# Edge groups halved from four columns to two in the gather and window-sum phase, with semaphore and SBUF allocations rearranged to suit

A Trainium2 kernel in raw Bass, reviewed for correctness before it was run.

## The reference

~~~python
import numpy as np
import jax
import jax.numpy as jnp
def _softmax(x, axis=-1):
    return jax.nn.softmax(x, axis=axis)
def _gelu(x):
    return jax.nn.gelu(x, approximate=True)
def _silu(x):
    return jax.nn.silu(x)
def _sigmoid(x):
    return jax.nn.sigmoid(x)
def _layernorm(x, axis=-1, eps=1e-05):
    m = jnp.mean(x, axis=axis, keepdims=True)
    v = jnp.var(x, axis=axis, keepdims=True)
    return (x - m) / jnp.sqrt(v + eps)
def _scatter_add(tgt, idx, src, axis=0):
    return tgt.at[idx].add(src)
def _segment_sum(src, seg, n):
    return jax.ops.segment_sum(src, seg, n)
kernel_name = 'mk_gps_d1_gnn_r8_b7d7e5'
def setup_inputs(seed: int=0):
    np.random.seed(seed)
    _w = jnp.asarray
    def _rec_inputs():
        import jax
        import jax.numpy as jnp
        _gk = jax.random.key(seed)
        x = -0.0002117 + 1 * jax.random.normal(jax.random.fold_in(_gk, 1), (6250, 512), jnp.float32)
        src = jax.random.randint(jax.random.fold_in(_gk, 2), (100000,), 0, 6250, jnp.int32)
        dst = jnp.minimum((6250 * jax.random.uniform(jax.random.fold_in(_gk, 3), (100000,)) ** 2.0).astype(jnp.int32), 49999)
        _o = jnp.argsort(dst, stable=True)
        src = src[_o]
        dst = dst[_o]
        return (x, src, dst)
    x, src, dst = _rec_inputs()
    def _L0_gnn_setup():
        import jax, jax.numpy as jnp
        import numpy as np
        N_NODES = 6250
        EMBED_DIM = 512
        N_EDGES = 100000
        NEG_SLOPE = 0.01
        key = jax.random.key(seed)
        k1, k2, k3 = jax.random.split(key, 3)
        X = jax.random.normal(k1, (N_NODES, EMBED_DIM), dtype=jnp.float32)
        W = jax.random.normal(k2, (EMBED_DIM, EMBED_DIM), dtype=jnp.float32) / np.sqrt(EMBED_DIM)
        b = jnp.zeros((EMBED_DIM,), dtype=jnp.float32)
        edge_index = jax.random.randint(k3, (2, N_EDGES), 0, N_NODES, dtype=jnp.int32)
        return {'X': X, 'W': W, 'b': b, 'edge_index': edge_index}
    _L0_gnn_all = _L0_gnn_setup()
    _L0_gnn_in = {k: v for k, v in _L0_gnn_all.items() if k in ('W', 'b')}
    del _L0_gnn_all
    def _L0_mix_setup():
        import jax, jax.numpy as jnp
        import numpy as np
        NUM_HEADS = 16
        EPS = 1e-15
        key = jax.random.key(seed)
        k1, k2, k3, k4 = jax.random.split(key, 4)
        B, N, C = (4, 2048, 512)
        x = jax.random.normal(k1, (B, N, C), dtype=jnp.float32)
        qkv_weight = jax.random.normal(k2, (3 * C, C), dtype=jnp.float32) * 0.02
        proj_weight = jax.random.normal(k3, (C, C), dtype=jnp.float32) * 0.02
        proj_bias = jax.random.normal(k4, (C,), dtype=jnp.float32) * 0.02
        return {'x': x, 'qkv_weight': qkv_weight, 'proj_weight': proj_weight, 'proj_bias': proj_bias}
    _L0_mix_all = _L0_mix_setup()
    _L0_mix_in = {k: v for k, v in _L0_mix_all.items() if k in ('qkv_weight', 'proj_weight', 'proj_bias')}
    del _L0_mix_all
    def _L0_ffn_setup():
        import jax, jax.numpy as jnp
        import numpy as np
        D_MODEL = 512
        D_FF = 256
        NUM_EXPERTS = 8
        TOP_K = 2
        key = jax.random.key(seed)
        k_x, k_g, k_w1, k_w2 = jax.random.split(key, 4)
        x = jax.random.normal(k_x, (8, 512, D_MODEL), dtype=jnp.float32)
        Wg = jax.random.normal(k_g, (D_MODEL, NUM_EXPERTS), dtype=jnp.float32) * (1.0 / np.sqrt(D_MODEL))
        W1 = jax.random.normal(k_w1, (NUM_EXPERTS, D_MODEL, D_FF), dtype=jnp.float32) * (1.0 / np.sqrt(D_MODEL))
        W2 = jax.random.normal(k_w2, (NUM_EXPERTS, D_FF, D_MODEL), dtype=jnp.float32) * (1.0 / np.sqrt(D_FF))
        return {'x': x, 'Wg': Wg, 'W1': W1, 'W2': W2}
    _L0_ffn_all = _L0_ffn_setup()
    _L0_ffn_in = {k: v for k, v in _L0_ffn_all.items() if k in ('Wg', 'W1', 'W2')}
    del _L0_ffn_all
    return {'x': x, 'src': src, 'dst': dst, 'L0_gnn_W': _L0_gnn_in['W'], 'L0_gnn_b': _L0_gnn_in['b'], 'L0_mix_qkv_weight': _L0_mix_in['qkv_weight'], 'L0_mix_proj_weight': _L0_mix_in['proj_weight'], 'L0_mix_proj_bias': _L0_mix_in['proj_bias'], 'L0_ffn_Wg': _L0_ffn_in['Wg'], 'L0_ffn_W1': _L0_ffn_in['W1'], 'L0_ffn_W2': _L0_ffn_in['W2']}
def reference(x, src, dst, L0_gnn_W, L0_gnn_b, L0_mix_qkv_weight, L0_mix_proj_weight, L0_mix_proj_bias, L0_ffn_Wg, L0_ffn_W1, L0_ffn_W2):
    import jax
    import jax.numpy as jnp
    def _L0_gnn_ref(X, W, b, edge_index):
        import jax, jax.numpy as jnp
        import numpy as np
        N_NODES = 6250
        EMBED_DIM = 512
        N_EDGES = 100000
        NEG_SLOPE = 0.01
        N = X.shape[0]
        loop = jnp.arange(N, dtype=edge_index.dtype)
        src = jnp.concatenate([edge_index[0], loop])
        dst = jnp.concatenate([edge_index[1], loop])
        deg = jax.ops.segment_sum(jnp.ones_like(dst, dtype=X.dtype), dst, num_segments=N)
        dinv = jnp.where(deg > 0, jax.lax.rsqrt(deg), 0.0)
        norm = dinv[src] * dinv[dst]
        H = X @ W
        msgs = H[src] * norm[:, None]
        out = jax.ops.segment_sum(msgs, dst, num_segments=N) + b
        return jnp.where(out >= 0, out, NEG_SLOPE * out)
    def _L0_mix_ref(x, qkv_weight, proj_weight, proj_bias):
        import jax, jax.numpy as jnp
        import numpy as np
        NUM_HEADS = 16
        EPS = 1e-15
        B, N, C = x.shape
        H = NUM_HEADS
        D = C // H
        qkv = (x @ qkv_weight.T).reshape(B, N, 3, C)
        q = jax.nn.relu(qkv[:, :, 0]).reshape(B, N, H, D)
        k = jax.nn.relu(qkv[:, :, 1]).reshape(B, N, H, D)
        v = qkv[:, :, 2].reshape(B, N, H, D)
        qf = q.astype(jnp.float32)
        kf = k.astype(jnp.float32)
        vf = v.astype(jnp.float32)
        v_pad = jnp.concatenate([vf, jnp.ones_like(vf[..., :1])], axis=-1)
        vk = jnp.einsum('bnhc,bnhd->bhcd', v_pad, kf)
        vk_q = jnp.einsum('bnhd,bhcd->bnhc', qf, vk)
        proj_input = (vk_q[..., :-1] / (vk_q[..., -1:] + EPS)).astype(x.dtype).reshape(B, N, C)
        return proj_input @ proj_weight.T + proj_bias
    def _L0_ffn_ref(x, Wg, W1, W2):
        import jax, jax.numpy as jnp
        import numpy as np
        D_MODEL = 512
        D_FF = 256
        NUM_EXPERTS = 8
        TOP_K = 2
        B, S, D = x.shape
        E = Wg.shape[-1]
        router_logits = jnp.einsum('bsd,de->bse', x, Wg)
        top_logits, top_idx = jax.lax.top_k(router_logits, TOP_K)
        top_w = jax.nn.softmax(top_logits, axis=-1)
        combine = jnp.sum(jax.nn.one_hot(top_idx, E, dtype=x.dtype) * top_w[..., None], axis=-2)
        xt = x.reshape(B * S, D)
        cw = combine.reshape(B * S, E)
        out = jnp.zeros_like(xt)
        for e in range(E):
            h = jax.nn.silu(xt @ W1[e]) @ W2[e]
            out = out + cw[:, e:e + 1] * h
        return out.reshape(B, S, D)
    edge_index = jnp.stack([src, dst])
    xn = _layernorm(x, axis=-1)
    x = x + _L0_gnn_ref(xn, L0_gnn_W, L0_gnn_b, edge_index) + _L0_mix_ref(xn[None], L0_mix_qkv_weight, L0_mix_proj_weight, L0_mix_proj_bias)[0]
    x = x + _L0_ffn_ref(_layernorm(x, axis=-1)[None], L0_ffn_Wg, L0_ffn_W1, L0_ffn_W2)[0]
    return x
_drawn_inputs = setup_inputs
def setup_inputs(seed=0):
    import zlib
    import numpy as np
    out = dict(_drawn_inputs(seed))
    spreads = {'L0_gnn_b': (0.0, 0.1)}
    factors = {'L0_mix_qkv_weight': 2.813, 'L0_mix_proj_weight': 2.827}
    for name, (base, spread) in spreads.items():
        noise = np.random.default_rng([zlib.crc32(name.encode()), seed]).standard_normal(out[name].shape)
        drawn = base * np.exp(spread * noise) if base else spread * noise
        out[name] = jnp.asarray(drawn.astype(out[name].dtype))
    for name, factor in factors.items():
        out[name] = (out[name] * factor).astype(out[name].dtype)
    return out
~~~

## The kernel before

This version passed the check below.

Parts that the change does not touch are left out, as marked.

~~~python
from contextlib import ExitStack
import concourse.bass as bass
from concourse import mybir
F32 = mybir.dt.float32
F32R = mybir.dt.float32r
F16 = mybir.dt.float16
BF16 = mybir.dt.bfloat16
I32 = mybir.dt.int32
U32 = mybir.dt.uint32
ALU = mybir.AluOpType
ACT = mybir.ActivationFunctionType
AX_X = mybir.AxisListType.X
P = 128
N, D = 6250, 512
E = 100000
H, DH = 16, 32
NEXP, FF = 8, 256
C = D // P
NT = -(-N // P)
LAST = N - (NT - 1) * P
ET = 16 * NT
GE = 4
NG = ET // GE
GPT = NG // NT
BATCH = ET // NT
ROWT = 8
ER = ET // ROWT
EFULL = E // (ROWT * P)
EREST = E - EFULL * ROWT * P
PAD_DST = 8191
XPARTS = 7
EARLY = NT * 2 // 7
NWB = 3 * D // P
PAIRS = 2 * NT * P // (2 * P) + NEXP
CHUNK = 7
AHEAD = 4
REGION = 2 ** 13
LOWEST = -3.0e38
LN_EPS = 1e-5
DIV_EPS = 1e-15
SLOPE = 0.01
TABLE_SCALE = 1024.0
assert ET * P >= E and ER <= P and NT % 2 == 1 and GPT == 4 and EREST > 0 and NT % XPARTS == 0
assert NT % CHUNK == 0 and CHUNK % 2 == 1 and REGION >= NT * P + 2 * P
def node_tiles(eng, body):
    with eng.Fori(0, NT // 2) as j:
        body(2 * j, 0, j)
        body(2 * j + 1, 1, j)
    body(NT - 1, 0, NT // 2)
def some_node_tiles(eng, body, first, end):
    with eng.Fori(first, end) as j:
        body(2 * j, 0, j)
        body(2 * j + 1, 1, j)
def tile_pairs(eng, body):
    assert NT % 8 == 1
    with eng.Fori(0, NT // 8) as j:
        for b in range(4):
            body(4 * j + b, 2, b)
    body(NT // 2, 1, 0)
def node_tiles_ahead(eng, start, finish):
    start(0, 0)
    with eng.Fori(0, NT // 2) as j:
        start(2 * j + 1, 1)
        finish(2 * j, 0)
# ... lines 65 to 67 left out
def staggered(eng, *stages):
    most = max(ahead for ahead, _ in stages)
    turns = NT // 4 * 4 - 4
    def run(t, b):
        for ahead, body in stages:
            if not isinstance(t, int) or 0 <= t + ahead < NT:
                body(t + ahead, (b + ahead) % 4)
    assert NT % 4 == 1 and most <= 4
    for t in range(-most, 0):
        run(t, t % 4)
    with eng.Fori(0, turns // 4) as j:
        for b in range(4):
            run(4 * j + b, b)
# ... lines 81 to 84 left out
def turn(pe, out, rows, ident, chunks=C):
    for c in range(chunks):
        last = pe.transpose(out[:, c * P:(c + 1) * P], rows[:, c * P:(c + 1) * P], ident)
    return last
def product(pe, out, left, right, chunks=C, ready=None):
    for c in range(chunks):
        if ready:
# ... lines 92 to 95 left out
    return last
def mix(nc, sb_in, ps_in, sem, turns, settle, acc, stats, k_sum, kv, ident, ones, dinv_down, x, q_rows, x2_rows,
        w_gnn, b_gnn, w_proj, b_proj):
    scope = ExitStack()
    with scope:
# ... lines 101 to 133 left out
        with nc.Block() as block:
            @block.sync
            def _(sp):
# ... lines 137 to 146 left out
                def load_x(t, b):
                    sp.wait_ge(x2_set, t + 1)
                    r = rows_of(t)
                    sp.dma_start(x_rows[b][0:r, :], x[bass.ds(t * P, r), :]).then_inc(x_loaded[b], 16)
                def store(t, b):
                    sp.wait_ge(x2_set, t + 5)
                    sp.dma_start(x2_rows[bass.ds(t * P, P), :], acc[:, t, :]).then_inc(x2_stored, 16)
                staggered(sp, (4, load_q), (3, load_x), (0, store))
                sp.wait_ge(x2_stored, 16 * NT)
            @block.gpsimd
            def _(pool):
# ... lines 158 to 166 left out
                def add_bias(t, b):
                    pool.wait_ge(x_loaded[b], (t - b) * 4 + 16)
                    pool.tensor_tensor(x_rows[b][:, :], x_rows[b][:, :], b_proj_rows[:, :], ALU.add
                                       ).then_inc(x_biased, 1)
                def add_up(t, b):
                    pool.wait_ge(g_set, t + 2)
                    settle(pool)
                    pool.tensor_tensor(acc[:, t, :], x_rows[b][:, :], g[b % 2][:, :], ALU.add).then_inc(x2_set, 1)
                staggered(pool, (3, times_k), (2, add_bias), (0, add_up))
            @block.tensor
# ... lines 177 to 221 left out
            def _(dve):
# ... lines 223 to 274 left out
                def moments(t, b):
                    dve.wait_ge(x2_set, t + 5)
                    settle(dve)
                    dve.bn_stats(stats[:, t, :], acc[:, t, :]).then_inc(stats_set, 1)
                staggered(dve, (2, low_parts), (3, divide), (0, moments), (1, add_products))
                dve.wait_ge(stats_set, NT)
def route(nc, sb_in, keep, ps_in, sem, turns, settle, acc, stats, ident, w_gate, w1, w2, sorted_rows):
    place = keep("place", [P, NT, 2], I32)
    top_w = keep("top_w", [P, 2, NT], F32)
# ... lines 284 to 289 left out
    with scope:
# ... lines 291 to 335 left out
        with nc.Block() as block:
# ... lines 337 to 353 left out
            def _(pool):
                pool.memset(zeros[:, :], 0.0).then_inc(const_set, 1)
                pool.memset(minus_half[:, :], -0.5).then_inc(const_set, 1)
                pool.memset(ones_b[:, :], 1.0).then_inc(const_set, 1)
# ... lines 358 to 370 left out
                for t in range(NT):
# ... lines 372 to 374 left out
                    for n in (0, 1):
                        pool.indirect_dma_start(sorted_rows, bass.IndirectOffsetOnAxis(place[:, t, n:n + 1], 0),
                                                acc[:, t, :], None).then_inc(scattered, 16)
                pool.wait_ge(scattered, 16 * 2 * NT)
            @block.tensor
# ... lines 380 to 428 left out
            def _(act):
                act.sem_inc(x_copied, 2)
                act.sem_inc(acc_set, CHUNK)
                with act.Fori(0, NT // CHUNK) as k:
                    for n, b in enumerate(bank_of):
# ... lines 434 to 436 left out
                        act.copy(xn_t[n][:, :, :].rearrange("p c n -> p (c n)"), ps_x[b][:, :]).then_inc(x_copied, 1)
                        act.copy(acc[:, t, :], xn[n][:, :]).then_inc(acc_set, 1)
                        if n in (3, CHUNK - 1):
                            act.wait_ge(gated, t + CHUNK + 1)
# ... lines 441 to 448 left out
            def _(dve):
# ... lines 450 to 479 left out
                def run(k, steps, before, in_chunk):
# ... lines 481 to 483 left out
                    settle(dve)
                def pick(values, top, number, one_hot):
                    return [
                        lambda: dve.tensor_reduce(top[:, :], values[:, :, :], AX_X, ALU.max),
# ... lines 488 to 589 left out
def experts(nc, sb_in, ps_in, sem, turns, settle, ident, x2_rows, sorted_rows, expert_rows, place, top_w,
            bounds, pair_row, rest_count, zeros, raw, w1, w2, out):
    scope = ExitStack()
    with scope:
        sb, ps = sb_in(scope), ps_in(scope)
        FC = FF // P
# ... lines 596 to 621 left out
        with nc.Block() as block:
# ... lines 623 to 762 left out
            def _(dve):
# ... lines 764 to 794 left out
                dve.wait_ge(x2_loaded, 16 * NT)
                with dve.Fori(0, NT // 4) as j:
                    for b in range(4):
                        combine(4 * j + b, b)
                combine(NT - 1, 0)
def build(nc, x, src, dst, w_gnn, b_gnn, w_qkv, w_proj, b_proj, w_gate, w1, w2, out, stop=4):
    table = nc.dram_tensor("gather_table", [NT * P, 2 * D], F16, kind="Internal").ap()
    q_rows = nc.dram_tensor("q_rows", [NT * P, D], F32, kind="Internal").ap()
    x2_rows = nc.dram_tensor("x2_rows", [NT * P, D], F32, kind="Internal").ap()
    sorted_rows = nc.dram_tensor("sorted_rows", [NEXP * REGION, D], F32, kind="Internal").ap()
    expert_rows = nc.dram_tensor("expert_rows", [(PAIRS + 1) * 2 * P, D], F32, kind="Internal").ap()
    window_rows = nc.dram_tensor("window_rows", [2 * NG], I32, kind="Internal").ap()
    everything = ExitStack()
    with everything:
        def sem(name):
            return everything.enter_context(nc.semaphore(name))
        def sb_in(scope):
            return lambda name, shape, dt: scope.enter_context(nc.sbuf_tensor(name, shape, dt))
        def ps_in(scope):
            return lambda name, shape: scope.enter_context(nc.psum_tensor(name, shape, F32))
        keep = sb_in(everything)
        ident = keep("ident", [P, P], F32)
        ones = keep("ones", [P, P], F32)
        mean = keep("mean", [P, NT], F32)
        rstd = keep("rstd", [P, NT], F32)
        dinv_down = keep("dinv_down", [P, NT], F32)
        real_row = keep("real_row", [P, 1], F32)
        acc_scope = everything.enter_context(ExitStack())
        acc = sb_in(acc_scope)("acc", [P, NT, D], F32)
        x2_stats = sb_in(acc_scope)("x2_stats", [P, NT, 6], F32)
        kv_scope = ExitStack()
        k_sum = sb_in(kv_scope)("k_sum", [P, D], F32)
        v = sb_in(kv_scope)("v", [P, D], F32)
        edge_scope = ExitStack()
        sb = sb_in(edge_scope)
        src_col = sb("src_col", [P, ET], I32)
        dst_col = sb("dst_col", [P, ET], F32)
        windows = sb("windows", [1, 2, NG], I32)
        tile_start = sb("tile_start", [P, NT], F32)
        iota = sb("iota", [P, P], BF16)
        w_t = [sb(f"w_qkv_t{n}", [P, C, 3 * D], F32R) for n in ("hi", "lo")]
        scope = ExitStack()
        with scope:
            sb, ps = sb_in(scope), ps_in(scope)
            edge_rows = [sb(f"{n}_rows", [P, ROWT * P], I32) for n in ("src", "dst")]
            edge_rows_f = [sb(f"{n}_rows_f", [P, ROWT * P], F32) for n in ("src", "dst")]
            w_ends = sb("window_ends", [P, 2, 2], F32)
            w_ends_i = sb("window_ends_i", [P, 2, 2], I32)
            w_tile_i = sb("window_tiles_i", [P, 2, 2], I32)
            w_clamped = sb("window_tiles", [P, 2, 2], I32)
            dst_i = sb("dst_i", [P, ET], I32)
            hi_i = sb("dst_tile_i", [P, ET], I32)
            dst_tile = sb("dst_tile", [P, ET], BF16)
            dst_in_tile = sb("dst_in_tile", [P, ET], BF16)
            number = sb("number", [P, P, BATCH], BF16)
            one_hot_lo = [r[:, :].bitcast(BF16).rearrange("p (n e) -> p n e", e=BATCH) for r in edge_rows]
            one_hot_hi = [sb(f"one_hot_hi{b}", [P, NT, BATCH], BF16) for b in (0, 1)]
            zeros = sb("zeros_b", [P, P], BF16)
            degree = sb("degree", [P, NT], F32)
            dinv_up = sb("dinv_up", [P, NT], F32)
            w_plain = [sb(f"w_plain{b}", [P, C, P], F32) for b in (0, 1)]
            stats = sb("stats", [P, NT, 6], F32)
            dinv, row_scale, var_eps, mean_sum, mean_gap, square_sum, gap_square, square_mean, minus_half = (
                sb(n, [P, NT], F32) for n in ("dinv", "row_scale", "var_eps", "mean_sum", "mean_gap",
                                              "square_sum", "gap_square", "square_mean", "minus_half"))
            parts = [r[:, :].bitcast(F16).rearrange("p (t a d) -> p t a d", t=2, a=2)
                     for r in edge_rows_f + edge_rows]
            w_rows = [sb(f"w_rows{b}", [P, D], F32) for b in (0, 1)]
            turned = [ps(f"turned{b}", [P, 512]) for b in (0, 1)]
            ps_deg = ps("ps_deg", [P, 512])
            per = NT // XPARTS
            edges_loaded = [sem("src_loaded"), sem("dst_loaded")]
            windows_stored, windows_loaded = sem("windows_stored"), sem("windows_loaded")
            w_loaded = [sem(f"w_loaded{b}") for b in (0, 1)]
            x_loaded = [sem(f"x_loaded{n}") for n in range(XPARTS)]
            tail_zeroed, number_set = sem("tail_zeroed"), sem("number_set")
            edges_padded, consts_set = sem("edges_padded"), sem("consts_set")
            edge_step = sem("edge_step")
            edges_turned = sem("edges_turned")
            edges_copied = sem("edges_copied")
            w_turned, w_copied, w_hi_set, w_lo_set = (sem(n) for n in ("w_turned", "w_copied", "w_hi_set", "w_lo_set"))
            one_hots_built = [sem(f"one_hots_built{b}") for b in (0, 1)]
            one_hots_used = sem("one_hots_used")
            degrees_summed, degree_set, roots_set = sem("degrees_summed"), sem("degree_set"), sem("roots_set")
            stats_set, moment_step, var_set = sem("stats_set"), sem("moment_step"), sem("var_set")
            acc_set, hi_part_set, lo_part_set = sem("acc_set"), sem("hi_part_set"), sem("lo_part_set")
            parts_stored = [sem(f"parts_stored{b}") for b in range(4)]
# ... lines 882 to 884 left out
            with nc.Block() as block:
                @block.sync
                def _(sp):
                    sp.wait_ge(edges_padded, 2)
                    for rows, col, loaded in zip(edge_rows, (src, dst), edges_loaded):
                        full = EFULL * ROWT * P
                        sp.dma_start(rows[0:EFULL, :], col[0:full].rearrange("(r e) -> r e", e=ROWT * P)
                                     ).then_inc(loaded, 16)
                        sp.dma_start(rows[EFULL:EFULL + 1, 0:EREST],
                                     col[full:E].rearrange("(r e) -> r e", r=1)).then_inc(loaded, 16)
                    sp.wait_ge(tail_zeroed, 1)
                    for n in range(XPARTS):
                        full = per - (n == XPARTS - 1)
                        sp.dma_start(acc[:, n * per:n * per + full, :],
                                     x[n * per * P:(n * per + full) * P, :].rearrange("(t p) d -> p t d", p=P)
                                     ).then_inc(x_loaded[n], 16)
                    sp.dma_start(acc[0:LAST, NT - 1, :], x[(NT - 1) * P:N, :]).then_inc(x_loaded[XPARTS - 1], 16)
                    with sp.Fori(0, NWB // 2) as j:
                        for b in (0, 1):
                            sp.wait_ge(w_turned, 2 * j + b + 1)
                            sp.dma_start(w_rows[b][:, :], w_qkv[bass.ds((2 * j + b) * P, P), :]
                                         ).then_inc(w_loaded[b], 16)
                    sp.wait_ge(edge_step, 8)
                    for side in (0, 1):
                        sp.dma_start(window_rows[side * NG:(side + 1) * NG].rearrange("(r g) -> r g", g=2),
                                     w_clamped[0:ER, side, :]).then_inc(windows_stored, 16)
                    sp.wait_ge(windows_stored, 32)
                    sp.dma_start(windows[:, :, :], window_rows.rearrange("(a s g) -> a s g", a=1, s=2)
                                 ).then_inc(windows_loaded, 16)
                    def store_parts(u, tiles, b):
                        sp.wait_ge(lo_part_set, u + 1)
                        sp.dma_start(table[bass.ds(2 * u * P, tiles * P), :].rearrange("(t p) d -> p t d", p=P),
                                     parts[b][:, 0:tiles, :, :].rearrange("p t a d -> p t (a d)")
                                     ).then_inc(parts_stored[b], 16)
# ... lines 919 to 923 left out
                def _(pool):
# ... lines 925 to 927 left out
                    pool.memset(ones[:, :], 1.0).then_inc(consts_set, 1)
                    pool.memset(zeros[:, :], 0.0).then_inc(consts_set, 1)
                    pool.iota(iota[:, :], [[1, P]], base=0, channel_multiplier=0,
                              allow_small_or_imprecise_dtypes=True).then_inc(consts_set, 1)
# ... lines 932 to 938 left out
                    pool.affine_select(out=real_row[:, :], in_=ones[:, 0:1], compare_op=ALU.is_gt, fill=0.0,
                                       base=LAST, pattern=[[0, 1]], channel_multiplier=-1).then_inc(consts_set, 1)
                    pool.memset(minus_half[:, :], -0.5).then_inc(consts_set, 1)
                    pool.wait_ge(consts_set, 7)
                    with pool.Fori(0, NWB // 2) as j:
                        for b in (0, 1):
                            cols = bass.ds((2 * j + b) * P, P)
# ... lines 946 to 954 left out
                def _(pe):
# ... lines 956 to 959 left out
                    for k in (0, 1):
                        pe.wait_ge(edge_step, k + 1)
                        for b in range(ROWT):
                            pe.wait_ge(edges_copied, n + 1)
                            pe.transpose(turned[n % 2][:, 0:ER], edge_rows_f[k][0:ER, b * P:(b + 1) * P],
                                         ident[0:ER, 0:ER]).then_inc(edges_turned, 1)
                            n += 1
                    pe.wait_ge(edges_copied, n + 2)
# ... lines 968 to 986 left out
                def _(act):
                    for b in range(4):
                        act.sem_inc(parts_stored[b], 16)
                    act.sem_inc(w_copied, 2)
                    with act.Fori(0, NWB // 2) as j:
                        for b in (0, 1):
                            act.wait_ge(w_turned, 2 * j + b + 3)
# ... lines 994 to 999 left out
                    def high_part(u, tiles, b):
                        act.wait_ge(acc_set, 2 * u + tiles)
                        act.wait_ge(parts_stored[b], (u - b) * 4 + 16)
                        settle(act)
                        act.copy(parts[b][:, 0:tiles, 0, :], acc[:, bass.ds(2 * u, tiles), :]).then_inc(hi_part_set, 1)
                    tile_pairs(act, high_part)
                @block.vector
                def _(dve):
                    dve.memset(acc[P - DH:P, NT - 1, :], 0.0).then_inc(tail_zeroed, 1)
                    dve.sem_inc(edges_copied, 2)
                    steps = 0
                    def step(ins):
                        nonlocal steps
                        ins.then_inc(edge_step, 1)
                        steps += 1
                    def after_steps():
                        dve.wait_ge(edge_step, steps)
                    for k in (0, 1):
                        dve.wait_ge(edges_loaded[k], 32)
                        step(dve.tensor_copy(edge_rows_f[k][0:ER, :], edge_rows[k][0:ER, :]))
                    after_steps()
                    dst_groups = edge_rows_f[1][0:ER, :].rearrange("r (g e) -> r g e", g=2)
                    step(dve.tensor_reduce(w_ends[0:ER, 0, :], dst_groups, AX_X, ALU.min))
                    step(dve.tensor_reduce(w_ends[0:ER, 1, :], dst_groups, AX_X, ALU.max))
                    after_steps()
                    step(dve.tensor_copy(w_ends_i[0:ER], w_ends[0:ER]))
                    after_steps()
                    step(dve.tensor_single_scalar(w_tile_i[0:ER], w_ends_i[0:ER], 7, ALU.arith_shift_right))
                    after_steps()
                    step(dve.tensor_scalar(w_clamped[0:ER, 0, :], w_tile_i[0:ER, 0, :], NT - 1, None, ALU.min))
                    step(dve.tensor_scalar(w_clamped[0:ER, 1, :], w_tile_i[0:ER, 1, :], NT - 1, 1,
                                           ALU.min, ALU.add))
                    assert steps == 8
                    n = 0
                    for k in (0, 1):
                        col = (src_col, dst_col)[k]
                        for b in range(ROWT):
                            dve.wait_ge(edges_turned, n + 1)
                            dve.tensor_copy(col[:, b:ET:ROWT], turned[n % 2][:, 0:ER]).then_inc(edges_copied, 1)
                            n += 1
                    dve.wait_ge(edges_copied, n + 2)
# ... lines 1041 to 1049 left out
                    dve.wait_ge(number_set, 1)
                    def one_hots(t, b, j):
                        dve.wait_ge(one_hots_used, t + 1)
                        for to, table_, n in ((one_hot_lo[b], dst_in_tile, P), (one_hot_hi[b][:, :, :], dst_tile, NT)):
                            these = table_[:, bass.ds(t * BATCH, BATCH)].rearrange("p (a e) -> p a e", a=1)
                            last = dve.tensor_tensor(to, number[:, 0:n, :], these.broadcast_to([P, n, BATCH]),
                                                     ALU.is_equal)
                        last.then_inc(one_hots_built[b], 1)
                    some_node_tiles(dve, one_hots, 0, EARLY)
                    for n in range(XPARTS):
                        dve.wait_ge(x_loaded[n], 16 + 16 * (n == XPARTS - 1))
                        settle(dve)
                        with dve.Fori(n * per, (n + 1) * per) as t:
                            dve.bn_stats(stats[:, t, :], acc[:, t, :]).then_inc(stats_set, 1)
                    dve.wait_ge(stats_set, NT)
                    moments = 0
                    def moment(ins):
                        nonlocal moments
                        ins.then_inc(moment_step, 1)
                        moments += 1
                    def after():
                        dve.wait_ge(moment_step, moments)
                    even, odd = stats[:, :, 1], stats[:, :, 4]
                    moment(dve.tensor_tensor(mean_sum[:, :], even, odd, ALU.add))
                    moment(dve.tensor_tensor(mean_gap[:, :], even, odd, ALU.subtract))
                    moment(dve.tensor_tensor(square_sum[:, :], stats[:, :, 2], stats[:, :, 5], ALU.add))
                    after()
                    moment(dve.tensor_scalar(mean[:, :], mean_sum[:, :], 0.5, None, ALU.mult))
# ... lines 1078 to 1093 left out
                    def scaled_rows(u, tiles, b):
                        for n in range(tiles):
                            t = 2 * u + n
                            dve.tensor_scalar(acc[:, t, :], acc[:, t, :], mean[:, bass.ds(t, 1)],
                                              row_scale[:, bass.ds(t, 1)], ALU.subtract, ALU.mult).then_inc(acc_set, 1)
                    def low_part(u, tiles, b):
# ... lines 1100 to 1115 left out
        with scope:
# ... lines 1117 to 1131 left out
            one_hot_built, pair_summed, pair_added = sem("one_hot_built"), sem("pair_summed"), sem("pair_added")
            x_loaded = [sem(f"x_loaded_b{b}") for b in (0, 1)]
            xn_set, xn_turned, xn_hi_set, xn_lo_set = sem("xn_set"), sem("xn_turned"), sem("xn_hi_set"), sem("xn_lo_set")
            q_ready, k_ready, v_ready = sem("q_ready"), sem("k_ready"), sem("v_ready")
            q_set, k_set, v_set, q_stored = sem("q_set"), sem("k_set"), sem("v_set"), sem("q_stored")
            k_added, kv_summed, zeros_set = sem("k_added"), sem("kv_summed"), sem("zeros_set")
            with nc.Block() as block:
                @block.sync
                def _(sp):
                    def load_x(t, b, j):
                        sp.wait_ge(xn_turned, t + 1)
                        r = rows_of(t)
                        sp.dma_start(x_rows[b][0:r, :], x[bass.ds(t * P, r), :]).then_inc(x_loaded[b], 16)
                    node_tiles(sp, load_x)
                @block.gpsimd
                def _(pool):
                    def gather(t, b, j):
                        pool.wait_ge(group_summed, GPT * t + 1)
                        settle(pool)
                        pool.tensor_copy(src_now[b][:, :], src_col[:, bass.ds(GPT * GE * t, GPT * GE)]
                                         ).then_inc(src_copied, 1)
                        pool.wait_ge(src_copied, t + 1)
                        for g in range(GPT):
                            pool.wait_ge(group_summed, GPT * t + g + 1)
                            settle(pool)
                            for e in range(GE):
                                pool.indirect_dma_start(
                                    ring[:, g, e, :, :].rearrange("p a d -> p (a d)"), None, table,
                                    bass.IndirectOffsetOnAxis(src_now[b][:, g * GE + e:g * GE + e + 1], 0)
                                ).then_inc(landed[g], 16)
                    node_tiles(pool, gather)
                @block.tensor
                def _(pe):
                    pe.sem_inc(group_summed, GPT)
                    pe.sem_inc(xn_turned, 2)
                    pe.wait_ge(zeros_set, 2)
                    pe.matmul(ps_kv[:, :], zeros[:, :], one_hot[:, 0, :, :].bitcast(BF16).rearrange("p e n -> p (e n)"),
                              start=True, stop=False, skip_group_check=True)
                    pe.matmul(ps_sum[:, 0, :], zeros[:, :], one_hot[:, 0, :, :].bitcast(BF16).rearrange("p e n -> p (e n)"),
                              start=True, stop=True).then_inc(pair_summed, 1)
                    pair = pe.alloc_register("pair")
                    pe.reg_mov(pair, 1)
                    def sum_group(t, g):
                        at = GPT * t + g
                        first = pe.value_load(windows[0:1, 0, bass.ds(at, 1)], min_val=0, max_val=NT - 1)
                        end = pe.value_load(windows[0:1, 1, bass.ds(at, 1)], min_val=1, max_val=NT)
                        pe.wait_ge(landed[g], 16 * GE * t + 16 * GE)
                        settle(pe)
                        with pe.Fori(first, end):
                            now = pe.snap(pair, min_val=1, max_val=NG * NT)
                            half = pe.snap(now % 2)
                            pe.wait_ge(one_hot_built, now)
                            settle(pe)
                            for e in range(GE):
                                for part in (0, 1):
                                    last = pe.matmul(ps_sum[:, half, :], one_hot[:, half, e, :], ring[:, g, e, part, :],
                                                     start=e == 0 and part == 0, stop=e == GE - 1 and part == 1)
                            last.then_inc(pair_summed, 1)
                            pe.reg_add(pair, now, 1)
                        pe.matmul(ps_mark[0:2, 0:2], zeros[:, 0:2], zeros[:, 0:2], start=True, stop=True
                                  ).then_inc(group_summed, 1)
                    def tile(t, b, j):
                        pe.wait_ge(xn_set, t + 1)
                        turn(pe, ps_turn, x_rows[b], ident[:, :]).then_inc(xn_turned, 1)
                        sum_group(t, 0)
                        pe.wait_ge(xn_lo_set, t + 1)
                        product(pe, ps_qv[:, :], xn_t, [w[:, :, 0:D] for w in w_t]).then_inc(q_ready, 1)
                        sum_group(t, 1)
                        product(pe, ps_k[:, :], xn_t, [w[:, :, D:2 * D] for w in w_t]).then_inc(k_ready, 1)
                        sum_group(t, 2)
                        pe.wait_ge(q_set, t + 1)
                        product(pe, ps_qv[:, :], xn_t, [w[:, :, 2 * D:3 * D] for w in w_t]).then_inc(v_ready, 1)
                        sum_group(t, 3)
                        pe.wait_ge(k_set, t + 1)
                        pe.wait_ge(v_set, t + 1)
                        for c in range(C):
                            cols = slice(c * P, (c + 1) * P)
                            last = pe.matmul(ps_kv[:, cols], v[:, cols], k[:, cols], start=False, stop=False,
                                             skip_group_check=True)
                        last.then_inc(kv_summed, 1)
                    node_tiles(pe, tile)
                    pe.matmul(ps_kv[:, :], zeros[:, :], one_hot[:, 0, :, :].bitcast(BF16).rearrange("p e n -> p (e n)"),
                              start=False, stop=True, skip_group_check=True).then_inc(kv_summed, 1)
                @block.scalar
                def _(act):
                    act.sem_inc(q_stored, 16)
                    def tile(t, b, j):
                        act.wait_ge(xn_turned, t + 3)
                        act.copy(xn_t[0][:, :, :].rearrange("p c n -> p (c n)"), ps_turn[:, :]).then_inc(xn_hi_set, 1)
                        act.wait_ge(q_ready, t + 1)
                        act.wait_ge(q_stored, 16 * t + 16)
# ... lines 1223 to 1226 left out
                        act.wait_ge(k_added, t + 1)
                        act.activation(k[:, :], ps_k[:, :], ACT.Relu).then_inc(k_set, 1)
                        act.wait_ge(v_ready, t + 1)
                        act.copy(v[:, :], ps_qv[:, :]).then_inc(v_set, 1)
                    node_tiles(act, tile)
                    act.wait_ge(q_stored, 16 * NT + 16)
                @block.vector
                def _(dve):
                    dve.memset(zeros[:, :], 0.0).then_inc(zeros_set, 1)
                    dve.memset(one_hot[:, 0, :, :], 0.0).then_inc(zeros_set, 1)
                    dve.memset(k_sum[:, :], 0.0).then_inc(k_added, 1)
                    dve.sem_inc(pair_added, 1)
                    pair, window_before = dve.alloc_register("pair"), dve.alloc_register("window_before")
                    dve.reg_mov(pair, 1)
                    dve.reg_mov(window_before, 0)
                    def add_pair(before, window):
                        dve.wait_ge(pair_summed, before + 1)
                        dve.wait_ge(pair_added, before + 1)
                        dve.tensor_tensor(acc[:, window, :], acc[:, window, :], ps_sum[:, before % 2, :], ALU.add
                                          ).then_inc(pair_added, 1)
                    def sum_group(t, g):
                        at = GPT * t + g
                        first = dve.value_load(windows[0:1, 0, bass.ds(at, 1)], min_val=0, max_val=NT - 1)
                        end = dve.value_load(windows[0:1, 1, bass.ds(at, 1)], min_val=1, max_val=NT)
                        with dve.Fori(first, end) as window:
                            now = dve.snap(pair, min_val=1, max_val=NG * NT)
                            half = dve.snap(now % 2)
                            start = tile_start[:, bass.ds(window, 1)]
                            for e in range(GE):
                                last = dve.tensor_scalar(one_hot[:, half, e, :], iota[:, :], start,
                                                         dst_col[:, bass.ds(at * GE + e, 1)], ALU.add, ALU.is_equal)
                            last.then_inc(one_hot_built, 1)
                            add_pair(now - 1, dve.snap(window_before, min_val=0, max_val=NT - 1))
                            dve.reg_add(pair, now, 1)
                            dve.reg_mov(window_before, window)
                    def normalise(t, b):
                        dve.wait_ge(x_loaded[b], (t - b) * 8 + 16)
                        dve.tensor_scalar(x_rows[b][:, :], x_rows[b][:, :], mean[:, bass.ds(t, 1)],
                                          rstd[:, bass.ds(t, 1)], ALU.subtract, ALU.mult).then_inc(xn_set, 1)
                    def tile(t, b, j):
                        sum_group(t, 0)
                        dve.wait_ge(xn_hi_set, t + 1)
                        dve.tensor_tensor(xn_t[1][:, :, :], ps_turn[:, :].rearrange("p (c n) -> p c n", c=C),
                                          xn_t[0][:, :, :].bitcast(F32), ALU.subtract).then_inc(xn_lo_set, 1)
                        for g in range(1, GPT):
                            sum_group(t, g)
                        dve.wait_ge(k_set, t + 1)
                        dve.wait_ge(k_added, t + 1)
# ... lines 1275 to 1278 left out
                    node_tiles(dve, tile)
                    dve.drain()
                    now = dve.snap(pair, min_val=1, max_val=NG * NT + 1)
                    add_pair(now - 1, dve.snap(window_before, min_val=0, max_val=NT - 1))
                    dve.wait_ge(kv_summed, NT + 1)
                    dve.tensor_copy(v[:, :], ps_kv[:, :])
        edge_scope.close()
        if stop < 3:
            return
        mix(nc, sb_in, ps_in, sem, turns, settle, acc, x2_stats, k_sum, v, ident, ones, dinv_down, x, q_rows, x2_rows,
            w_gnn, b_gnn, w_proj, b_proj)
        kv_scope.close()
        if stop < 4:
            return
        def right(name, shape, dt):
            return everything.enter_context(nc.sbuf_tensor(name, shape, dt, side="right"))
        routing = route(nc, sb_in, right, ps_in, sem, turns, settle, acc, x2_stats, ident, w_gate, w1, w2,
                        sorted_rows)
        acc_scope.close()
        experts(nc, sb_in, ps_in, sem, turns, settle, ident, x2_rows, sorted_rows, expert_rows, *routing, w1, w2, out)
_INS = ['x', 'src', 'dst', 'L0_gnn_W', 'L0_gnn_b', 'L0_mix_qkv_weight', 'L0_mix_proj_weight',
        'L0_mix_proj_bias', 'L0_ffn_Wg', 'L0_ffn_W1', 'L0_ffn_W2']
def kernel(**inputs):
    import numpy as _np
    import concourse.bacc as _bacc
# ... lines 1304 to 1307 left out
    for name in _INS:
        a = _np.ascontiguousarray(inputs[name])
        arrays[f"in_{name}"] = a
        args.append(nc.dram_tensor(f"in_{name}", a.shape, _mybir.dt.from_np(a.dtype), kind="ExternalInput").ap())
    args.append(nc.dram_tensor("out_0", (N, D), _mybir.dt.float32, kind="ExternalOutput").ap())
    build(nc, *args, stop=4)
    r = _run(nc, [arrays], core_ids=[0])
    return r.results[0]["out_0"]
~~~

## The change

The edge aggregation now works in groups of two 128-edge columns instead of four. Each group spans fewer destination tiles, so less one-hot work is done on windows that a group barely touches. The group count per node tile becomes eight and the PE interleaves two groups between its dense products. To pay for the extra `landed` semaphores and the larger window table, the x loads share one semaphore and `x2_stats` moves to the right side of SBUF after the edge phase. The zero operand for the PSUM-opening matmuls is now taken over both halves of `one_hot`, so that it stays 512 columns wide.

~~~diff
--- before.py
+++ after.py
@@ -18,9 +18,9 @@
 C = D // P
 NT = -(-N // P)
 LAST = N - (NT - 1) * P
 ET = 16 * NT
-GE = 4
+GE = 2
 NG = ET // GE
 GPT = NG // NT
 BATCH = ET // NT
 ROWT = 8
@@ -39,9 +39,9 @@
 LN_EPS = 1e-5
 DIV_EPS = 1e-15
 SLOPE = 0.01
 TABLE_SCALE = 1024.0
-assert ET * P >= E and ER <= P and NT % 2 == 1 and GPT == 4 and EREST > 0 and NT % XPARTS == 0
+assert ET * P >= E and ER <= P and NT % 2 == 1 and GPT % 4 == 0 and EREST > 0 and NT % XPARTS == 0
 assert NT % CHUNK == 0 and CHUNK % 2 == 1 and REGION >= NT * P + 2 * P
 def node_tiles(eng, body):
     with eng.Fori(0, NT // 2) as j:
         body(2 * j, 0, j)
@@ -820,9 +820,8 @@
         dinv_down = keep("dinv_down", [P, NT], F32)
         real_row = keep("real_row", [P, 1], F32)
         acc_scope = everything.enter_context(ExitStack())
         acc = sb_in(acc_scope)("acc", [P, NT, D], F32)
-        x2_stats = sb_in(acc_scope)("x2_stats", [P, NT, 6], F32)
         kv_scope = ExitStack()
         k_sum = sb_in(kv_scope)("k_sum", [P, D], F32)
         v = sb_in(kv_scope)("v", [P, D], F32)
         edge_scope = ExitStack()
@@ -837,12 +836,12 @@
         with scope:
             sb, ps = sb_in(scope), ps_in(scope)
             edge_rows = [sb(f"{n}_rows", [P, ROWT * P], I32) for n in ("src", "dst")]
             edge_rows_f = [sb(f"{n}_rows_f", [P, ROWT * P], F32) for n in ("src", "dst")]
-            w_ends = sb("window_ends", [P, 2, 2], F32)
-            w_ends_i = sb("window_ends_i", [P, 2, 2], I32)
-            w_tile_i = sb("window_tiles_i", [P, 2, 2], I32)
-            w_clamped = sb("window_tiles", [P, 2, 2], I32)
+            w_ends = sb("window_ends", [P, 2, ROWT // GE], F32)
+            w_ends_i = sb("window_ends_i", [P, 2, ROWT // GE], I32)
+            w_tile_i = sb("window_tiles_i", [P, 2, ROWT // GE], I32)
+            w_clamped = sb("window_tiles", [P, 2, ROWT // GE], I32)
             dst_i = sb("dst_i", [P, ET], I32)
             hi_i = sb("dst_tile_i", [P, ET], I32)
             dst_tile = sb("dst_tile", [P, ET], BF16)
             dst_in_tile = sb("dst_in_tile", [P, ET], BF16)
@@ -865,9 +864,9 @@
             per = NT // XPARTS
             edges_loaded = [sem("src_loaded"), sem("dst_loaded")]
             windows_stored, windows_loaded = sem("windows_stored"), sem("windows_loaded")
             w_loaded = [sem(f"w_loaded{b}") for b in (0, 1)]
-            x_loaded = [sem(f"x_loaded{n}") for n in range(XPARTS)]
+            x_loaded = sem("x_loaded")
             tail_zeroed, number_set = sem("tail_zeroed"), sem("number_set")
             edges_padded, consts_set = sem("edges_padded"), sem("consts_set")
             edge_step = sem("edge_step")
             edges_turned = sem("edges_turned")
@@ -896,18 +895,18 @@
                     for n in range(XPARTS):
                         full = per - (n == XPARTS - 1)
                         sp.dma_start(acc[:, n * per:n * per + full, :],
                                      x[n * per * P:(n * per + full) * P, :].rearrange("(t p) d -> p t d", p=P)
-                                     ).then_inc(x_loaded[n], 16)
-                    sp.dma_start(acc[0:LAST, NT - 1, :], x[(NT - 1) * P:N, :]).then_inc(x_loaded[XPARTS - 1], 16)
+                                     ).then_inc(x_loaded, 16)
+                    sp.dma_start(acc[0:LAST, NT - 1, :], x[(NT - 1) * P:N, :]).then_inc(x_loaded, 16)
                     with sp.Fori(0, NWB // 2) as j:
                         for b in (0, 1):
                             sp.wait_ge(w_turned, 2 * j + b + 1)
                             sp.dma_start(w_rows[b][:, :], w_qkv[bass.ds((2 * j + b) * P, P), :]
                                          ).then_inc(w_loaded[b], 16)
                     sp.wait_ge(edge_step, 8)
                     for side in (0, 1):
-                        sp.dma_start(window_rows[side * NG:(side + 1) * NG].rearrange("(r g) -> r g", g=2),
+                        sp.dma_start(window_rows[side * NG:(side + 1) * NG].rearrange("(r g) -> r g", g=ROWT // GE),
                                      w_clamped[0:ER, side, :]).then_inc(windows_stored, 16)
                     sp.wait_ge(windows_stored, 32)
                     sp.dma_start(windows[:, :, :], window_rows.rearrange("(a s g) -> a s g", a=1, s=2)
                                  ).then_inc(windows_loaded, 16)
@@ -1017,9 +1016,9 @@
                     for k in (0, 1):
                         dve.wait_ge(edges_loaded[k], 32)
                         step(dve.tensor_copy(edge_rows_f[k][0:ER, :], edge_rows[k][0:ER, :]))
                     after_steps()
-                    dst_groups = edge_rows_f[1][0:ER, :].rearrange("r (g e) -> r g e", g=2)
+                    dst_groups = edge_rows_f[1][0:ER, :].rearrange("r (g e) -> r g e", g=ROWT // GE)
                     step(dve.tensor_reduce(w_ends[0:ER, 0, :], dst_groups, AX_X, ALU.min))
                     step(dve.tensor_reduce(w_ends[0:ER, 1, :], dst_groups, AX_X, ALU.max))
                     after_steps()
                     step(dve.tensor_copy(w_ends_i[0:ER], w_ends[0:ER]))
@@ -1055,13 +1054,12 @@
                             last = dve.tensor_tensor(to, number[:, 0:n, :], these.broadcast_to([P, n, BATCH]),
                                                      ALU.is_equal)
                         last.then_inc(one_hots_built[b], 1)
                     some_node_tiles(dve, one_hots, 0, EARLY)
-                    for n in range(XPARTS):
-                        dve.wait_ge(x_loaded[n], 16 + 16 * (n == XPARTS - 1))
-                        settle(dve)
-                        with dve.Fori(n * per, (n + 1) * per) as t:
-                            dve.bn_stats(stats[:, t, :], acc[:, t, :]).then_inc(stats_set, 1)
+                    dve.wait_ge(x_loaded, 16 * (XPARTS + 1))
+                    settle(dve)
+                    with dve.Fori(0, NT) as t:
+                        dve.bn_stats(stats[:, t, :], acc[:, t, :]).then_inc(stats_set, 1)
                     dve.wait_ge(stats_set, NT)
                     moments = 0
                     def moment(ins):
                         nonlocal moments
@@ -1164,11 +1162,12 @@
                 def _(pe):
                     pe.sem_inc(group_summed, GPT)
                     pe.sem_inc(xn_turned, 2)
                     pe.wait_ge(zeros_set, 2)
-                    pe.matmul(ps_kv[:, :], zeros[:, :], one_hot[:, 0, :, :].bitcast(BF16).rearrange("p e n -> p (e n)"),
+                    nothing = one_hot[:, :, :, :].bitcast(BF16).rearrange("p h e n -> p (h e n)")
+                    pe.matmul(ps_kv[:, :], zeros[:, :], nothing,
                               start=True, stop=False, skip_group_check=True)
-                    pe.matmul(ps_sum[:, 0, :], zeros[:, :], one_hot[:, 0, :, :].bitcast(BF16).rearrange("p e n -> p (e n)"),
+                    pe.matmul(ps_sum[:, 0, :], zeros[:, :], nothing,
                               start=True, stop=True).then_inc(pair_summed, 1)
                     pair = pe.alloc_register("pair")
                     pe.reg_mov(pair, 1)
                     def sum_group(t, g):
@@ -1189,29 +1188,32 @@
                             last.then_inc(pair_summed, 1)
                             pe.reg_add(pair, now, 1)
                         pe.matmul(ps_mark[0:2, 0:2], zeros[:, 0:2], zeros[:, 0:2], start=True, stop=True
                                   ).then_inc(group_summed, 1)
+                    def sum_quarter(t, quarter):
+                        for g in range(quarter * GPT // 4, (quarter + 1) * GPT // 4):
+                            sum_group(t, g)
                     def tile(t, b, j):
                         pe.wait_ge(xn_set, t + 1)
                         turn(pe, ps_turn, x_rows[b], ident[:, :]).then_inc(xn_turned, 1)
-                        sum_group(t, 0)
+                        sum_quarter(t, 0)
                         pe.wait_ge(xn_lo_set, t + 1)
                         product(pe, ps_qv[:, :], xn_t, [w[:, :, 0:D] for w in w_t]).then_inc(q_ready, 1)
-                        sum_group(t, 1)
+                        sum_quarter(t, 1)
                         product(pe, ps_k[:, :], xn_t, [w[:, :, D:2 * D] for w in w_t]).then_inc(k_ready, 1)
-                        sum_group(t, 2)
+                        sum_quarter(t, 2)
                         pe.wait_ge(q_set, t + 1)
                         product(pe, ps_qv[:, :], xn_t, [w[:, :, 2 * D:3 * D] for w in w_t]).then_inc(v_ready, 1)
-                        sum_group(t, 3)
+                        sum_quarter(t, 3)
                         pe.wait_ge(k_set, t + 1)
                         pe.wait_ge(v_set, t + 1)
                         for c in range(C):
                             cols = slice(c * P, (c + 1) * P)
                             last = pe.matmul(ps_kv[:, cols], v[:, cols], k[:, cols], start=False, stop=False,
                                              skip_group_check=True)
                         last.then_inc(kv_summed, 1)
                     node_tiles(pe, tile)
-                    pe.matmul(ps_kv[:, :], zeros[:, :], one_hot[:, 0, :, :].bitcast(BF16).rearrange("p e n -> p (e n)"),
+                    pe.matmul(ps_kv[:, :], zeros[:, :], nothing,
                               start=False, stop=True, skip_group_check=True).then_inc(kv_summed, 1)
                 @block.scalar
                 def _(act):
                     act.sem_inc(q_stored, 16)
@@ -1232,9 +1234,9 @@
                     act.wait_ge(q_stored, 16 * NT + 16)
                 @block.vector
                 def _(dve):
                     dve.memset(zeros[:, :], 0.0).then_inc(zeros_set, 1)
-                    dve.memset(one_hot[:, 0, :, :], 0.0).then_inc(zeros_set, 1)
+                    dve.memset(one_hot[:, :, :, :], 0.0).then_inc(zeros_set, 1)
                     dve.memset(k_sum[:, :], 0.0).then_inc(k_added, 1)
                     dve.sem_inc(pair_added, 1)
                     pair, window_before = dve.alloc_register("pair"), dve.alloc_register("window_before")
                     dve.reg_mov(pair, 1)
@@ -1284,15 +1286,16 @@
                     dve.tensor_copy(v[:, :], ps_kv[:, :])
         edge_scope.close()
         if stop < 3:
             return
+        def right(name, shape, dt):
+            return everything.enter_context(nc.sbuf_tensor(name, shape, dt, side="right"))
+        x2_stats = right("x2_stats", [P, NT, 6], F32)
         mix(nc, sb_in, ps_in, sem, turns, settle, acc, x2_stats, k_sum, v, ident, ones, dinv_down, x, q_rows, x2_rows,
             w_gnn, b_gnn, w_proj, b_proj)
         kv_scope.close()
         if stop < 4:
             return
-        def right(name, shape, dt):
-            return everything.enter_context(nc.sbuf_tensor(name, shape, dt, side="right"))
         routing = route(nc, sb_in, right, ps_in, sem, turns, settle, acc, x2_stats, ident, w_gate, w1, w2,
                         sorted_rows)
         acc_scope.close()
         experts(nc, sb_in, ps_in, sem, turns, settle, ident, x2_rows, sorted_rows, expert_rows, *routing, w1, w2, out)
~~~

## The check

The check is the build for the chip, then a run in the instruction-level simulator with its race detector on. The run must end, and the outputs must be finite and agree with the reference within bounds. The ways it can end:

A. it passes
B. a data race: two accesses to the same memory (SBUF, PSUM or DRAM) that nothing orders, a PSUM bank conflict among them
C. a semaphore race: a wait that different increments can meet, or an increment or clear that is not ordered with a wait and can change what the wait sees
D. deadlock or hang: instructions wait on each other for ever, whether the build finds the cycle, the simulator stops, or the run times out
E. NaN or inf turns up in an output or on the way
F. wrong values: finite, but they differ from the reference by more than the check allows
G. a read of memory that was never written or still holds another tile's data, or an access out of bounds
H. the build refuses the kernel: no space, an operand or instruction that the hardware rules do not allow, or a check of the builder such as low-precision accumulation
I. the chip stops the program with an error

## The review, before the run

Constants: NT=49, ET=784, GE=2, NG=392, GPT=8, ER=98. The new assert `GPT % 4 == 0` holds.

**Initial zero matmuls against the first one-hot (least trusted).** `one_hot` is [P, 2, GE, P]. With GE=4 one half was 512 columns, and both opening matmuls read `one_hot[:, 0, :, :]` only. With GE=2 the operand is `nothing = one_hot[:, :, :, :]...`, which is 2·2·128 = 512 columns and covers both halves.

The PE reads it for `ps_kv` and `ps_sum`. It signals only with `.then_inc(pair_summed, 1)` on the second matmul.

On the vector engine `pair` starts at 1, so the first trip has `half = now % 2` = 1. It writes `one_hot[:, 1, e, :]` with `dve.tensor_scalar`. Only after that does `add_pair(now - 1, ...)` run `dve.wait_ge(pair_summed, before + 1)`, that is `pair_summed >= 1`. The wait that proves the opening matmuls finished therefore comes after the write.

Other paths from PE to DVE before that write:
- `zeros_set` runs from DVE to PE, which is the wrong direction.
- `xn_hi_set` is waited on only after `sum_group(t, 0)`.
- The first `normalise` presumably precedes the tile loop. It waits on `x_loaded[b]`, which SP issues after `xn_turned`. The PE raises that with `pe.sem_inc(xn_turned, 2)` before the matmuls.
- The windows come from the previous block.

None carries the matmuls' completion. Engines run independent streams ordered only by semaphores (the Trainium skill, "Trainium Architecture — The Big Picture"), so this is an unordered write after read on half 1. Before the change half 0 was first rewritten by pair 2, after the pair 1 trip had waited on `pair_summed`.

The values would survive, because `zeros` times any finite operand is zero. A detector of unordered accesses should still object. The widened `dve.memset(one_hot[:, :, :, :], 0.0)` also adds a same-engine write-after-write on half 1 with no wait.

**Later one-hot reuse.** Pair n writes half n%2 after trip n−1 waited for pair n−2 to be summed. Safe. The closing `nothing` matmul follows the PE's last `wait_ge(one_hot_built, now)`, and DVE writes no further one-hot. Safe.

**Ring and gathers.** `group_summed` starts at 8. Tile t group g waits for 8t+g+1, which is group g of tile t−1. `landed[g]` rises by 32 per tile and the PE waits for 32t+32. Safe, if the hidden `ring` and `landed` are sized by GPT. `src_now[b]` is rewritten only after tile t−2 has been fully summed.

**Interleaving.** `sum_quarter` gives groups 0–1, 2–3, 4–5, 6–7. DVE makes `xn_lo_set` after group 0, before the PE needs it after group 1. The PE's group 1 waits on DVE, which waits on ACT's copy of a turn already issued. No cycle.

**Merged `x_loaded`.** Eight DMAs add 128, and `16 * (XPARTS + 1)` is 128. Only the full total is awaited, so no partial count can satisfy it.

**Windows.** A row of 1024 edges splits into four groups of 256, and 98·4 = 392 = NG. The last row has 672 real edges, so its fourth group is all padding: 8191>>7 = 63 clamps to first 48, end 49. That is one trip with no matching destination. Safe.

**Space.** In the first scope the visible tensors come to about 210,000 bytes against about 208 KiB usable (the Trainium skill, "SBUF — State Buffer"). In the gather scope `windows` adds 1568, while `one_hot` gives back 1024 and `x2_stats` 1176. Semaphores: six fewer for x, presumably four more for `landed`. `x2_stats` now stays allocated through `experts`, a small H risk. Its right-side bytes may overlap edge-phase tensors, but a later block uses them.

**Numerics.** Only the fp32 accumulation grouping changes.

Chances: A 13%, B 74%, C 2%, D 2%, E 1%, F 1%, G 2%, H 4%, I 1%.

Forecast: B.

## The result

The version failed with a data race.

~~~text
RaceCondition: Single-core race (core 0)
WRITE(one_hot) without proper synchronization with prior op READ(one_hot) which is PE instruction #852, but this WRITE is only synchronized with PE instructions through #850.
Prior Instruction I-1188 :  PE Matmult out=[dt.float32@ps_sum_set:[[1024, 128], [1, 512]]] in=[dt.bfloat16@one_hot_set:[[512, 128], [1, 512]], dt.bfloat16@zeros_b2_set:[[128, 128], [1, 128]]] start_tensor_calc=True stop_tensor_calc=True tile_size=(128, 128) tile_position=(0, 0)  update:S[pair_summed]++1
Current Instruction I-3058 : DVE TensorScalarPtr out=[dt.float16@one_hot_set:R[DVE_tmp_3056][[512, 128], [1, 128]]] in=[dt.bfloat16@iota_set:[[128, 128], [1, 128]], dt.float32@tile_start_set:R[DVE_tmp_3061][[49, 128], [1, 1]], dt.float32@dst_col_set:R[DVE_tmp_3067][[784, 128], [1, 1]]] op0=AluOpType.add reverse0=False op1=AluOpType.is_equal reverse1=False apply_transpose=False is_tensor_scalar_addr=False is_scalar_tensor_tensor=False is_tensor_tensor_scan=False negate_second_output=False 
~~~

## The repair

A later version passed the same check. Against the failing version:

~~~diff
--- before.py
+++ after.py
@@ -1156,20 +1156,20 @@
                                 pool.indirect_dma_start(
                                     ring[:, g, e, :, :].rearrange("p a d -> p (a d)"), None, table,
                                     bass.IndirectOffsetOnAxis(src_now[b][:, g * GE + e:g * GE + e + 1], 0)
                                 ).then_inc(landed[g], 16)
                     node_tiles(pool, gather)
                 @block.tensor
                 def _(pe):
                     pe.sem_inc(group_summed, GPT)
                     pe.sem_inc(xn_turned, 2)
-                    pe.wait_ge(zeros_set, 2)
-                    nothing = one_hot[:, :, :, :].bitcast(BF16).rearrange("p h e n -> p (h e n)")
+                    pe.wait_ge(zeros_set, 1)
+                    nothing = zeros[:, :].rearrange("p (a n) -> p a n", a=1).broadcast_to([P, C, P])
                     pe.matmul(ps_kv[:, :], zeros[:, :], nothing,
                               start=True, stop=False, skip_group_check=True)
                     pe.matmul(ps_sum[:, 0, :], zeros[:, :], nothing,
                               start=True, stop=True).then_inc(pair_summed, 1)
                     pair = pe.alloc_register("pair")
                     pe.reg_mov(pair, 1)
                     def sum_group(t, g):
                         at = GPT * t + g
                         first = pe.value_load(windows[0:1, 0, bass.ds(at, 1)], min_val=0, max_val=NT - 1)
@@ -1229,19 +1229,18 @@
                         act.wait_ge(k_added, t + 1)
                         act.activation(k[:, :], ps_k[:, :], ACT.Relu).then_inc(k_set, 1)
                         act.wait_ge(v_ready, t + 1)
                         act.copy(v[:, :], ps_qv[:, :]).then_inc(v_set, 1)
                     node_tiles(act, tile)
                     act.wait_ge(q_stored, 16 * NT + 16)
                 @block.vector
                 def _(dve):
                     dve.memset(zeros[:, :], 0.0).then_inc(zeros_set, 1)
-                    dve.memset(one_hot[:, :, :, :], 0.0).then_inc(zeros_set, 1)
                     dve.memset(k_sum[:, :], 0.0).then_inc(k_added, 1)
                     dve.sem_inc(pair_added, 1)
                     pair, window_before = dve.alloc_register("pair"), dve.alloc_register("window_before")
                     dve.reg_mov(pair, 1)
                     dve.reg_mov(window_before, 0)
                     def add_pair(before, window):
                         dve.wait_ge(pair_summed, before + 1)
                         dve.wait_ge(pair_added, before + 1)
                         dve.tensor_tensor(acc[:, window, :], acc[:, window, :], ps_sum[:, before % 2, :], ALU.add
~~~

## Which parts matter

Each of these was run through the same check:

- only the part of the repair at lines 1165 to 1166 (from `pe.wait_ge(zeros_set, 2)`) of the failing version: failed with a data race ("RaceCondition: Single-core race (core 0) / WRITE(one_hot) without proper synchronization with prior op WRITE(one_hot) which is DVE instruction #264, but this WRITE is only synchronized with DVE instructions through #262. / Prior Instruction I-2999 : DVE Memset out=[dt.uint32@one_hot_set:[[256, 128], [1, 256]]] mode=Const constant=0  update:S[zeros_set]++1")
- only the part of the repair at lines 1238 to 1238 (from `dve.memset(one_hot[:, :, :, :], 0.0).then_inc(zeros_set, 1)`) of the failing version: deadlocked ("DeadlockException: Deadlock detected! / simulate(): machine quiescent with 10 timeline(s) still parked — deadlock: /   core 0 I-1023: parked on SemWait { wait: SyncWait { sync_type: semaphore, id: 144, ant_name: Some("group_summed"), wait_mode: sem_ge_reg, wait_value: None, wait_reg: Some("Pool_tmp_1020") }, receive_overhead_ns: 8 }")

## Why

The fault comes from widening the zero operand to both halves of `one_hot` while the first one-hot write goes to half 1, ahead of the wait that would order it.

**The lines.** The opening matmuls read `nothing = one_hot[:, :, :, :].bitcast(BF16).rearrange("p h e n -> p (h e n)")`, 2·2·128 = 512 columns covering halves 0 and 1. The one signal attached to these matmuls is `pair_summed`, raised by the second. This is the prior instruction in the message: a Matmult into `ps_sum` with `update:S[pair_summed]++1`.

**The order of events.** DVE sets `dve.reg_mov(pair, 1)`. On the first trip of the first `sum_group`, `half = dve.snap(now % 2)` is 1, and `dve.tensor_scalar(one_hot[:, half, e, :], ...)` writes half 1. Only then does `add_pair(now - 1, ...)` execute `dve.wait_ge(pair_summed, before + 1)`, with `before` = 0. That is DVE's first wait that the opening matmuls can satisfy. Every later trip has already passed it, so only the first trip's writes are exposed. The message agrees: the WRITE is synchronised with PE through #850, and the read is #852.

Before the change the operand was half 0 alone. Half 0 is first rewritten on the second trip, after the wait on `pair_summed`. Half 1 was neither cleared nor read by these lines.

**A second hazard behind it.** `dve.memset(one_hot[:, :, :, :], 0.0)` now also covers half 1, and nothing orders DVE's first one-hot write after it. The tool reported the PE read first. The run with only lines 1165 to 1166 repaired reports this one: `WRITE(one_hot)` against the prior `DVE Memset` with `update:S[zeros_set]++1`.

**The repair.** `nothing` becomes `zeros` broadcast to [P, C, P], still 4·128 = 512 columns. The PE then reads `one_hot` only where it waits on `one_hot_built`. Deleting the memset removes the second hazard. The two belong together: the memset's only purpose in the lines shown was to give the opening matmuls finite data. This is a cure, since both conflicting accesses are gone.

The wait must fall from 2 to 1 with the deletion. The run that only deletes the memset shows why. In code order the PE first executes `pe.sem_inc(group_summed, GPT)` and `pe.sem_inc(xn_turned, 2)`, then `pe.wait_ge(zeros_set, 2)`. DVE raises `zeros_set` once, so the PE stays there and no later `group_summed` increment happens. The Pool's tile 0 waits ask for 1 to 8, all met by the initial 8. Its first tile 1 wait asks for `GPT * t + 1` = 9, which fits the parked `group_summed` wait; the message does not print the value.

**Unrelated lines.** The merged `x_loaded`, the wider window tables, `sum_quarter` and the moved `x2_stats` all remain in the version that passes. `GE = 2` remains too: it halved the width of one half and so prompted the widening, but is not itself at fault.

**Not settled.** The message gives the one-hot offset as a register, so half 1 is counted from the code. What #850 is, is not shown. The new operand and the new wait value were not run apart. Waiting on `pair_summed` before the first one-hot write might also order both hazards (not run).

## On a chip

The PE race should leave values intact on a chip: the other matmul operand is `zeros`, and `one_hot` holds only fp16 zeros and ones after the memset, whose bits are finite when read as bf16 too, so the product is zero whichever is read; this rests on the code. For the memset against the first one-hot write, a late memset would erase part of that one-hot, but nothing shown measures whether it can land late.

## The review in hindsight

The review was right, and for the reason the tool gave. The deciding step was to count `pair` from 1, so that the first trip writes half 1, and then to place that write before `dve.wait_ge(pair_summed, before + 1)` in code order. It then checked the other paths from PE to DVE (`zeros_set`, `xn_hi_set`, the x load through `xn_turned`) and found that none carries the matmuls' completion.

It also named the second hazard: the widened memset "adds a same-engine write-after-write on half 1 with no wait". The run with only the PE part of the repair stopped on a write of `one_hot` against that memset. The review gave it a single sentence after the main finding and did not say that moving the matmuls to another operand would still leave a race.

## What to carry to other kernels

When an operand that borrows part of a double buffer is widened, recheck which half the first trip writes and whether the wait that ends the borrowed read comes before that write. Check the initialising write as well: the partial repair here still raced with the memset on the same engine. A constant operand is safer taken from a buffer that nothing rewrites. When an initialiser that increments a semaphore is deleted, recount every wait on that semaphore, as the deadlocked run shows.
